# A change to a kernel

A Trainium2 kernel in raw Bass. Each change is traced through the code before it is run; then its result is given, and at the end why.

## The inputs

From the reference program:

~~~python
kernel_name = 'mk_gnn_ffn_d2_gnn_r8_f85f87'
~~~

The reference program's inputs, by name, type and shape:

~~~text
x: float32 [6250, 256]
src: int32 [200000]
dst: int32 [200000]
L0_gnn_W: float32 [256, 8, 32]
L0_gnn_att_src: float32 [8, 32]
L0_gnn_att_dst: float32 [8, 32]
L0_gnn_bias: float32 [256]
L0_ffn_gamma: float32 [256]
L0_ffn_beta: float32 [256]
L0_ffn_Wr: float32 [256, 8]
L0_ffn_br: float32 [8]
L0_ffn_W1: float32 [8, 256, 512]
L0_ffn_b1: float32 [8, 512]
L0_ffn_W2: float32 [8, 512, 256]
L0_ffn_b2: float32 [8, 256]
L1_gnn_W_f: float32 [128, 256]
L1_gnn_W_b: float32 [128, 256]
L1_gnn_bias_param: float32 [256]
L1_ffn_gate_w: float32 [256, 8]
L1_ffn_gate_b: float32 [8]
L1_ffn_w1: float32 [8, 256, 1024]
L1_ffn_b1: float32 [8, 1024]
L1_ffn_w2: float32 [8, 1024, 256]
L1_ffn_b2: float32 [8, 256]
~~~

## The kernel

This version passes the check below. Parts that the changes do not touch are left out, as marked.

~~~python
from contextlib import ExitStack
import concourse.bass as bass
from concourse import mybir
F32 = mybir.dt.float32
BF16 = mybir.dt.bfloat16
I32 = mybir.dt.int32
ALU = mybir.AluOpType
ACT = mybir.ActivationFunctionType
AX = mybir.AxisListType
P = 128
EPS = 1e-5
# ... lines 12 to 24 stand in the diff
FAR_SRC = 64 * P
class Shapes:
    def __init__(self, x, src, gat_W, w1, w2):
        self.N, self.D = x.shape
        self.E = src.shape[0]
        self.H = gat_W.shape[1]
        self.HD = gat_W.shape[2]
        self.NT = -(-self.N // P)
# ... lines 33 to 39 left out
        self.G1 = (2 * self.N + self.NX1 * (TOK1 - 1)) // TOK1
# ... lines 41 to 43 left out
        self.BG = -(-(self.BLOCKS + 1) // P)
        self.PARTS = -(-self.E // P)
        self.PG = -(-self.PARTS // P)
        self.BATCH = -(-(self.BLOCKS + self.NT) // STEPS)
        self.SG = -(-(self.BATCH * STEPS + STEPS) // P)
        self.SUPER = 2 * -(-(self.PARTS + self.N) // (2 * P))
        assert self.ROWS > self.N and self.PG * P <= self.BG * P * (BLK // P)
# ... lines 51 to 56 stand in the diff
        self.nc, self.ctx = nc, ctx
        self.used = []
    def sem(self, name):
        self.used.append(self.nc.alloc_semaphore(name))
        return self.used[-1]
# ... lines 62 to 67 left out
    def sb(self, ctx, name, shape, dt=F32):
        return ctx.enter_context(self.nc.sbuf_tensor(name, shape, dt))
    def ps(self, ctx, name, shape, dt=F32):
        return ctx.enter_context(self.nc.psum_tensor(name, shape, dt))
    def dram(self, name, shape, dt=F32):
        return self.nc.dram_tensor(name, shape, dt, kind="Internal").ap()
class Chain:
    def __init__(self, eng, sem, start=0):
        self.eng, self.sem, self.n = eng, sem, start
    def mark(self, ins):
        ins.then_inc(self.sem, 1)
        self.n = self.n + 1
    def link(self, ins):
        self.mark(ins)
        self.eng.wait_ge(self.sem, self.n)
# ... lines 83 to 86 left out
        self.nc, self.engine, self.row, self.depth, self.lag, self.top = nc, engine, row, depth, lag, top
        self.at = {}
# ... lines 89 to 97 left out
def staged(eng, steps, stages, depth, tables=()):
# ... lines 99 to 121 left out
def rows_of(dram, S):
    full = dram[0:(S.NT - 1) * P, :].rearrange("(i p) d -> p i d", p=P)
    tail = dram[(S.NT - 1) * P:S.N, :]
    return full, tail
def setup(k, S, ins, C, pj):
    nc = k.nc
    ld = k.sem("weights_loaded")
# ... lines 129 to 131 left out
    with ExitStack() as ctx:
# ... lines 133 to 137 left out
        wi = k.sb(ctx, "window_int", [P, S.NT], I32)
# ... lines 139 to 202 left out
def project_nodes(k, S, C, tag, x_res, rhs, n_out, out_sb, xn_all=None, affine=None, zeroed=(), xn_rows=None):
# ... lines 204 to 211 left out
    pj = k.sem(f"{tag}_product_ready")
# ... lines 213 to 220 left out
        sd = k.sb(ctx, f"{tag}_std", [P, GROUP])
# ... lines 222 to 326 left out
                def transpose(j):
                    pe.wait_ge(ln, g * ops + (head + (j + 1) * per_row))
                    if j >= 2:
                        pe.wait_ge(tc, g * GROUP + (j - 1))
                    for c in range(2):
                        last = pe.transpose(pt[:, j % 2, c * P:(c + 1) * P], xn[:, j, c * P:(c + 1) * P],
                                            C.ident[:, :])
                    last.then_inc(tp, 1)
# ... lines 335 to 350 left out
class Projection:
    FIRST = 4
    def __init__(self, k, S, C, T, ctx, x, x_dram):
        self.nc, self.S, self.C, self.T, self.x, self.x_dram = k.nc, S, C, T, x, x_dram
# ... lines 355 to 361 left out
        self.pj = k.sem("gat_product_ready")
# ... lines 363 to 368 left out
        self.sd = k.sb(ctx, "x_std", [P, S.NT])
        self.rs = k.sb(ctx, "x_rstd", [P, S.NT])
    def products(self, k, ctx):
        S = self.S
        self.n_out = S.D + 2 * S.H
        self.xT = k.sb(ctx, "x_T", [P, GROUP, 2, P])
        self.pr = k.sb(ctx, "gat_products", [P, S.NT, self.n_out])
        self.rest = k.sb(ctx, "terms_rest", [P, GROUP, S.H])
# ... lines 377 to 381 left out
        S = self.S
        act.wait_ge(self.xl, 1)
        full, tail = rows_of(self.x_dram, S)
# ... lines 385 to 391 left out
    def statistics(self, dve, n):
        lo, hi = self.half(n)
# ... lines 394 to 398 left out
        dve.nop(nofuse=True)
        for t in range(lo, hi):
            dve.bn_aggr(self.mv[:, t, :], self.st[:, t, :]).then_inc(self.ls, 1)
    def root(self, act, n):
        lo, hi = self.half(n)
        act.wait_ge(self.ls, 2 * hi)
        self.nc.scalar.activation(self.sd[:, lo:hi], self.mv[:, lo:hi, 1], ACT.Sqrt, bias=self.C.eps[:, 0:1]).then_inc(self.rt, 1)
    def scales(self, dve, n):
        lo, hi = self.half(n)
        dve.wait_ge(self.rt, n + 1)
        dve.reciprocal(self.rs[:, lo:hi], self.sd[:, lo:hi]).then_inc(self.rc, 1)
    def normal(self, dve, g):
        if g in (0, self.FIRST):
            dve.wait_ge(self.rc, 1 if g == 0 else 2)
        for t in range(g * GROUP, (g + 1) * GROUP):
            dve.tensor_scalar(self.x[:, t, :], self.x[:, t, :], self.mv[:, t, 0:1], self.rs[:, t:t + 1],
                              ALU.subtract, ALU.mult).then_inc(self.nn, 1)
    def multiply(self, pe, g):
        def transpose(t):
            pe.wait_ge(self.nn, t + 1)
            if t >= 2:
                pe.wait_ge(self.tc, t - 1)
            for c in range(2):
                last = pe.transpose(self.pt[:, t % 2, c * P:(c + 1) * P], self.x[:, t, c * P:(c + 1) * P], self.C.ident[:, :])
            last.then_inc(self.tp, 1)
# ... lines 424 to 435 left out
    def copy(self, act, g):
# ... lines 437 to 442 left out
        for t in range(first, first + GROUP):
# ... lines 444 to 446 left out
            self.nc.scalar.copy(self.pr[:, t, :], self.po[:, t % 2, 0:self.n_out]).then_inc(self.ev, 1)
    def terms(self, dve, g):
        S = self.S
        c = Chain(dve, self.tk, 4 * g)
        at = slice(g * GROUP, (g + 1) * GROUP)
        terms = self.pr[:, at, S.W - 1:S.W - 1 + S.H]
        part = self.C.adst[:, at, :].rearrange("p n (s h) -> p s n h", s=3)
        dve.wait_ge(self.ev, (g + 1) * GROUP)
        c.link(dve.tensor_copy(part[:, 0, :, :], terms))
        c.link(dve.tensor_tensor(self.rest[:, :, :], terms, part[:, 0, :, :], ALU.subtract))
        dve.memset(self.pr[:, at, S.W - 1:S.W], 1.0).then_inc(self.tm, 1)
        c.link(dve.tensor_copy(part[:, 1, :, :], self.rest[:, :, :]))
        c.link(dve.tensor_tensor(self.rest[:, :, :], self.rest[:, :, :], part[:, 1, :, :], ALU.subtract))
        dve.tensor_copy(part[:, 2, :, :], self.rest[:, :, :])
    def store(self, sp, g):
        S = self.S
        a, b = g * GROUP, (g + 1) * GROUP
        sp.wait_ge(self.tm, g + 1)
        sp.dma_start(self.T.h[a * P:b * P, :].rearrange("(i p) d -> p i d", p=P), self.pr[:, a:b, 0:S.W]).then_inc(self.hs, 16)
    def stored(self, sp):
        sp.wait_ge(self.hs, 16 * (self.S.NT // GROUP))
def edge_lists(k, S, ins, T, pj):
    nc = k.nc
    BG = S.BG
# ... lines 471 to 477 stand in the diff
    st = k.sem("edge_lists_stored")
    with ExitStack() as ctx:
        si = k.sb(ctx, "src_int", [P, BG, BLK], I32)
        di = k.sb(ctx, "dst_int", [P, BG, BLK + 2], I32)
        hi_i = k.sb(ctx, "src_hi_int", [P, BG, BLK], I32)
        low = k.sb(ctx, "src_low", [P, BG, BLK])
        val = k.sb(ctx, "edge_code", [P, BG, BLK])
        sf = k.sb(ctx, "src_float", [P, BG, BLK])
# ... lines 486 to 493 stand in the diff
        own = slice(1, 1 + BLK)
# ... lines 495 to 497 left out
        def _(pool):
# ... lines 499 to 504 stand in the diff
            (si[0:rest, full, :], src[at:at + rest * BLK].rearrange("(p e) -> p e", e=BLK)),
            (di[0:rest, full, own], dst[at:at + rest * BLK].rearrange("(p e) -> p e", e=BLK)),
# ... lines 507 to 511 left out
            (di[:, 0:full, 1 + BLK:2 + BLK], cells(BLK, BLK, P, full)),
            (di[0:rest, full, 1 + BLK:2 + BLK], cells(at + BLK, BLK, rest, 1)[:, 0, :]),
# ... lines 514 to 520 stand in the diff
                return dram.rearrange("(g p) c -> p g c", p=P)[:, :, a * BLK:(a + 1) * BLK]
# ... lines 522 to 534 left out
        def _(dve):
# ... lines 536 to 542 stand in the diff
            c.mark(dve.tensor_scalar(flat(hi_i), flat(si), P.bit_length() - 1, None, ALU.arith_shift_right))
# ... lines 544 to 551 stand in the diff
            c.mark(dve.scalar_tensor_tensor(out=val[:, :, :], in0=di[:, :, own], scalar=float(S.NT), in1=hi_i[:, :, :],
# ... lines 553 to 559 left out
            pj.root(act, 0)
# ... lines 561 to 567 stand in the diff
        self.tb = k.sem("count_table_ready")
# ... lines 569 to 573 left out
        self.cr = k.sem("codes_local")
# ... lines 575 to 582 stand in the diff
        self.vr = k.sb(ctx, "part_rows", [P, 2, 2, P])
        self.vx = k.sb(ctx, "rest_rows", [P, self.rest, 2, P])
        self.row = k.sb(ctx, "codes_out", [P, 2, 2 * P], BF16)
        self.rx = k.sb(ctx, "rest_codes_out", [P, self.rest, 2 * P], BF16)
        self.pd = k.ps(ctx, "source_counts_ps", [P, 512])
# ... lines 588 to 590 left out
    def load(self, act):
        act.dma_start(self.hi[:, :], self.T.hi[:, :]).then_inc(self.ld, 16)
        act.dma_start(self.lo[:, :], self.T.lo[:, :]).then_inc(self.ld, 16)
    def rest_at(self, t):
        return range(self.rest) if isinstance(t, int) and t == 1 else ()
    def store(self, sp):
        def put(n, s, row, sem):
            sp.wait_ge(self.tc, n + 1)
            sp.nop(nofuse=True)
            sp.dma_start(self.T.codes[bass.ds(s, 1), :, :].rearrange("a p c -> p (a c)"), row).then_inc(sem, 16)
# ... lines 601 to 605 left out
    def stored(self, sp):
        for m in range(2):
            sp.wait_ge(self.cs[m], 16 * (self.S.G1 // 2))
        sp.wait_ge(self.xs, 16 * self.rest)
# ... lines 610 to 670 left out
    def copy(self, act):
        def stage(i, b, t, first):
# ... lines 673 to 675 left out
            self.nc.scalar.copy(self.row[:, b, :], self.pt[:, 0:2 * P]).then_inc(self.tc, 1)
# ... lines 677 to 685 left out
    def keep(self, dve):
        dve.wait_ge(self.cu, self.steps)
        dve.tensor_scalar(self.C.in_deg[:, :], self.pd[:, 0:self.S.NT], 1.0, None, ALU.add)
def edge_tables(k, S, C, ins, T, pj):
# ... lines 690 to 703 stand in the diff
    ui = k.sem("part_places_ready")
# ... lines 705 to 711 left out
    sg = k.sems("step_rows_gathered", SG)
    sd = k.sem("step_rows_local")
# ... lines 714 to 734 stand in the diff
        sb_i = k.sb(ctx, "step_block_int", [P, SG], I32)
        ss = k.sb(ctx, "step_shared", [P, SG])
        sw = k.sb(ctx, "step_window", [P, SG])
        sw_i = k.sb(ctx, "step_window_int", [P, SG], I32)
        s0 = k.sb(ctx, "step_first_node", [P, SG])
        pe_i = k.sb(ctx, "part_ends_int", [P, 3, PG], I32)
        pe_f = k.sb(ctx, "part_ends", [P, 3, PG])
# ... lines 742 to 746 left out
        uf = k.sb(ctx, "unit_column_sums", [P, 2, NQ + 1])
# ... lines 748 to 764 stand in the diff
            rows, rest = n // PG, n % PG
            lo = -(-max(-first, 0) // P)
# ... lines 767 to 776 left out
        part_loads = [*ends_of(0, PB, pe_i[:, 0, :]), *ends_of(P - 1, PB - 1, pe_i[:, 1, :]),
                      *ends_of(-1, PB, pe_i[:, 2, :]),
# ... lines 779 to 790 stand in the diff
            sp.wait_ge(zr, 1)
            sp.dma_start(T.steps.rearrange("(p f) c -> p (f c)", p=P), zero[:, :]).then_inc(zd, 16)
            sp.wait_ge(bs, 1)
            sp.dma_start(T.window.rearrange("(j p) -> p j", p=P), sw_i[:, :],
                         allow_slow_non_contiguous=True).then_inc(ws, 16)
            sp.wait_ge(us, 16 * PG)
            sp.dma_start(us_r[:, :, :], T.steps[0:NQ * P, :].rearrange("(s p) c -> p s c", p=P),
# ... lines 798 to 816 stand in the diff
            pool.memset(pe_i[:, 0, :], -5).then_inc(io, 1)
# ... lines 818 to 820 left out
            pool.memset(pe_i[0:1, 2, 0:1], -1).then_inc(pd, 1)
            pool.iota(kn_i[:, :], pattern=[[P, NQ]], base=0, channel_multiplier=1).then_inc(io, 1)
            pool.wait_ge(zd, 16)
            pool.wait_ge(ui, 1)
            for j in range(PG):
                pool.indirect_dma_start(
                    out=T.steps[:, :], out_offset=bass.IndirectOffsetOnAxis(ap=pl[:, j:j + 1], axis=0),
                    in_=pv[:, j, :], in_offset=None).then_inc(us, 16)
# ... lines 829 to 842 stand in the diff
            c.link(dve.tensor_copy(kn[:, :], kn_i[:, :]))
            pj.normal(dve, 0)
            pj.statistics(dve, 1)
            dve.wait_ge(ul, 16 * len(part_loads))
            dve.wait_ge(pd, 1)
# ... lines 848 to 850 left out
            c.link(dve.tensor_tensor(pn[:, :], pe_f[:, 1, :], pe_f[:, 2, :], ALU.subtract))
            c.link(dve.tensor_tensor(pn[:, :], pn[:, :], pv[:, :, 1], ALU.add))
# ... lines 853 to 891 stand in the diff
            for g in (3, 4):
                pj.normal(dve, g)
# ... lines 894 to 901 stand in the diff
            dve.wait_ge(uc, 1)
# ... lines 903 to 912 left out
            dve.nop(nofuse=True).then_inc(bi, 1)
# ... lines 914 to 926 left out
        def _(pe):
# ... lines 928 to 948 stand in the diff
            pe.matmul(pg[:, A_SUM:A_SUM + 2 * NQ], C.upper[:, :], steps, start=True, stop=False)
            pe.matmul(pg[:, A_SUM:A_SUM + 2 * NQ], C.ident[:, :], steps, start=False, stop=True)
            pe.matmul(pg[:, A_COL:A_COL + 2 * NQ], C.ones[:, :], steps, start=True, stop=True).then_inc(uc, 1)
            pj.multiply(pe, 5)
            pe.wait_ge(bi, 1)
            pe.matmul(pg[:, A_WIN:A_WIN + NQ], C.ones[0:1, :], ug[0:1, 1, :], start=True, stop=True).then_inc(ub, 1)
            pj.multiply(pe, 6)
        @block.scalar
        def _(act):
# ... lines 958 to 963 left out
            for j in range(SG):
                act.wait_ge(xp, j + 1)
                nc.scalar.copy(sx[:, j, :, :].rearrange("p k t -> p t k"), px[:, :, :]).then_inc(xc, 1)
            pj.copy(act, 5)
            pj.copy(act, 6)
def gat_edges(k, S, C, T, acc):
    nc = k.nc
    H, HD, HW, W, NT = S.H, S.HD, S.HW, S.W, S.NT
    NB = S.BATCH
    RING = 4
    FEATS = W - 1
    TH = TILES * H
    PIECES = 3
    BANKS = 4
    PART = TILES // 4
# ... lines 979 to 981 left out
    wt = k.sem("gat_windows_loaded")
# ... lines 983 to 1000 left out
    eq = k.sem("gat_exponents_ready")
    ex = k.sem("gat_numerators_ready")
    ms = k.sem("gat_messages_ready")
    rp = k.sem("gat_rescale_ready")
    rs = k.sem("gat_window_rescaled")
    sc = k.sem("gat_step_summed")
    ad = k.sem("gat_step_added")
    ch = k.sem("gat_exponent_chain")
    with ExitStack() as ctx:
# ... lines 1010 to 1029 left out
        junk = k.sb(ctx, "gat_junk", [TH, 2, TILES])
# ... lines 1031 to 1037 left out
        pW = k.ps(ctx, "gat_numerators_ps", [P, TILES, H])
# ... lines 1039 to 1046 left out
        def rounds(eng, slot, tail):
            for n in range(RING):
                slot(n, 0, n)
# ... lines 1050 to 1056 stand in the diff
                tab[0:1, bass.ds(first, n)], engines=(engine,), min_val=0, max_val=NT - 1,
                skip_runtime_bounds_check_because="the windows were clamped to their range when they were built")
            return values
        @block.sync
        def _(sp):
            sp.dma_start(tab[:, :], T.window.rearrange("(b k) -> b k", b=1)).then_inc(wt, 16)
# ... lines 1063 to 1106 left out
        def _(act):
# ... lines 1108 to 1120 left out
            def turned_onehots(n, i, a):
# ... lines 1122 to 1124 left out
                flat = oT[:, :, :].rearrange("p t e -> p (t e)")
# ... lines 1126 to 1144 left out
        def _(dve):
# ... lines 1146 to 1164 left out
            def totals(k, i, a):
                b = a % RING
                dve.wait_ge(lg[b], i * 32 + 32)
                dve.wait_ge(xt, k + 1)
                dve.tensor_tensor_scan(run[:, 0, :], fl[:, b, 0, :], pX, NEG_BIG, ALU.add, ALU.max).then_inc(ch, 1)
                dve.tensor_tensor_scan(run[:, 1, ::-1], fl[:, b, 1, ::-1], pXM[:, 0, ::-1], NEG_BIG, ALU.add, ALU.max).then_inc(ch, 1)
                dve.wait_ge(ch, k * CHAIN + 2)
                dve.tensor_scalar(rhs[:, 0, :], tsel[:, :], run[:, 0, P - 1:P], None, ALU.mult)
                dve.tensor_scalar(rhs[:, 1, :], tsel[:, :], run[:, 1, 0:1], None, ALU.mult).then_inc(ct, 1)
# ... lines 1174 to 1186 left out
            def maxima(k, a):
                b = a % RING
                dve.wait_ge(ce, k + 1)
                for n in range(2):
                    dve.tensor_tensor_reduce(out=junk[:, n, :], in0=pH[:, A_CAR + n * TILES:A_CAR + (n + 1) * TILES],
                                             in1=tsel[:, :], scale=1.0, scalar=0.0, op0=ALU.mult, op1=ALU.add,
                                             accum_out=car[:, n:n + 1]).then_inc(ch, 1)
# ... lines 1194 to 1213 left out
            def messages(j, a, n):
                b = a % RING
                if n == 0:
                    dve.wait_ge(ex, j + 1)
                rows = g[:, b, n * PART:(n + 1) * PART, 0:FEATS].rearrange("p t (h c) -> p t h c", c=HW)
                dve.tensor_tensor(rows[:, :, :, 0:HD], rows[:, :, :, 0:HD],
                                  pW[:, n * PART:(n + 1) * PART, :].unsqueeze(3).to_broadcast([P, PART, H, HD]),
                                  ALU.mult).then_inc(ms, 1)
            def window(w):
                return acc[:, bass.ds(w, 1), :].rearrange("p a c -> p (a c)")
            def rescale(j, w):
                dve.wait_ge(rp, j + 1)
                until(dve, ad, j * STEPS)
                rows = window(w)[:, 0:FEATS]
                dve.scalar_tensor_tensor(out=rows, in0=pH[:, A_RES:A_RES + FEATS], scalar=1.0, in1=rows,
                                         op0=ALU.add, op1=ALU.mult).then_inc(rs, 1)
            def add(j, s, w):
                dve.wait_ge(sc, j * STEPS + (s + 1))
                if s:
                    dve.wait_ge(ad, j * STEPS + s)
                else:
                    dve.wait_ge(rs, j + 1)
                dve.tensor_tensor(window(w), window(w), po[:, s % BANKS, 0:W], ALU.add).then_inc(ad, 1)
            def slot(n, i, a):
                chain, now, tail = 1 <= a <= NB, 2 <= a <= NB + 1, 3 <= a <= NB + 2
                h = STEPS // 2
                if now and tail:
                    w = windows(mybir.EngineType.DVE, (n - 3) * STEPS + h, STEPS)
                elif now:
# ... lines 1243 to 1275 stand in the diff
        def _(pe):
            pe.wait_ge(cn, 11)
            pe.transpose(pXM[0:H, 0, :], esel[:, :], C.ident[:, :]).then_inc(cn, 1)
            pe.wait_ge(cn, 13)
            pe.wait_ge(wt, 16)
# ... lines 1281 to 1288 left out
            def turn_terms(k):
# ... lines 1290 to 1292 left out
                pe.transpose(pX, u[:, :], C.ident[:, :]).then_inc(xt, 1)
# ... lines 1294 to 1297 left out
            def move_carries(k, a):
# ... lines 1299 to 1303 left out
                pe.transpose(pH[0:1, A_PREV:A_PREV + H], pp[:, :], C.ident[0:H, 0:H]).then_inc(ce, 1)
            def turn_maxima(k):
                pe.wait_ge(mx, k + 1)
# ... lines 1307 to 1314 stand in the diff
                for t in range(SUB):
                    last = pe.matmul(po[:, s % BANKS, 0:W], o[:, b, s * SUB + t, :], g[:, b, s * SUB + t, :],
                                     start=t == 0, stop=t == SUB - 1)
                last.then_inc(sc, 1)
# ... lines 1319 to 1326 left out
            def slot(n, i, a):
                chain, now, tail = 1 <= a <= NB, 2 <= a <= NB + 1, 3 <= a <= NB + 2
                h = STEPS // 2
                if a < NB:
# ... lines 1331 to 1356 stand in the diff
    nc = k.nc
    NT, H, HD, HW, D = S.NT, S.H, S.HD, S.HW, S.D
# ... lines 1359 to 1364 left out
    with ExitStack() as ctx:
# ... lines 1366 to 1369 left out
        last = NG - 1
# ... lines 1371 to 1374 left out
        def _(sp):
            full, tail = rows_of(x_dram, S)
            sp.wait_ge(xm, 1)
            for g in range(NG):
# ... lines 1379 to 1381 left out
                if g < last:
                    sp.dma_start(x[:, b, :, :], full[:, g * GROUP:(g + 1) * GROUP, :]).then_inc(xl[b], 16)
# ... lines 1384 to 1405 left out
def zero_fill(eng, bufs, zf, sem):
    n = 0
    for buf in bufs:
        flat = buf.rearrange("(p r) d -> p (r d)", p=P)
        for at in range(0, flat.shape[1], ZCOLS):
# ... lines 1411 to 1414 left out
def combine_and_split(k, S, C, T, weight, rows, x_res, z, zb3):
    nc = k.nc
    NG, W = S.NT // GROUP, S.D
# ... lines 1418 to 1428 left out
    pj = k.sem("mid_product_ready")
# ... lines 1430 to 1432 left out
    rr = k.sem("rests_ready")
# ... lines 1434 to 1440 left out
        sd = k.sb(ctx, "mid_std", [P, GROUP])
# ... lines 1442 to 1534 left out
            def add(g):
                for n in range(2):
                    dve.wait_ge(wd, 2 * g + n + 1)
                    if n:
                        dve.wait_ge(xa, 2 * g + n)
                    dve.tensor_tensor(x_res[:, at(g), :], x_res[:, at(g), :], y[:, g % 2, n, :, :], ALU.add).then_inc(xa, 1)
# ... lines 1541 to 1548 left out
            def normal(g):
                dve.wait_ge(rt, g + 1)
                dve.reciprocal(rs[:, :], sd[:, :]).then_inc(rc, 1)
                dve.wait_ge(rc, g + 1)
                for t in tiles(g):
                    j = t % GROUP
                    if g:
                        dve.wait_ge(tp, t + 1 - GROUP)
                    dve.tensor_scalar(xn[:, j, :], x_res[:, t, :], mv[:, j, 0:1], rs[:, j:j + 1],
                                      ALU.subtract, ALU.mult).then_inc(nn, 1)
# ... lines 1559 to 1593 left out
            def transpose(t):
                pe.wait_ge(nn, t + 1)
                if t >= 2:
                    pe.wait_ge(tc, t - 1)
                for c in range(2):
                    last = pe.transpose(pt[:, t % 2, c * P:(c + 1) * P], xn[:, t % GROUP, c * P:(c + 1) * P], C.ident[:, :])
                last.then_inc(tp, 1)
# ... lines 1601 to 1613 left out
    NT, NQ, NC = S.NT, S.SUPER, CHUNKS
# ... lines 1615 to 1652 left out
        py = k.ps(ctx, "back_ps", [P, 512])
# ... lines 1654 to 1828 left out
    NT = S.NT
# ... lines 1830 to 1879 left out
def route(k, S, C, tag, tok, logits, bias, choices, n_exp, capacity, src_of, dst_of, weight, gtab):
    nc = k.nc
    NT, X = S.NT, n_exp
# ... lines 1883 to 1892 left out
    RING = 4
# ... lines 1894 to 1898 left out
        both = k.sb(ctx, f"{tag}_both", [P, NT, X])
# ... lines 1900 to 1906 left out
        zero = k.sb(ctx, f"{tag}_zero", [P, max(NT, X)])
# ... lines 1908 to 1911 left out
        sl = k.sb(ctx, f"{tag}_slot", [P, NT])
# ... lines 1913 to 1916 left out
        hi = k.sb(ctx, f"{tag}_slot_tile", [P, choices, NT])
        lo = k.sb(ctx, f"{tag}_slot_lane", [P, choices, NT])
# ... lines 1919 to 1923 left out
        spare = k.sb(ctx, f"{tag}_spare_row", [P, tiles])
# ... lines 1925 to 1928 left out
        grid = [P, NT, X]
# ... lines 1930 to 2057 left out
    wl = k.sems(f"{tag}_weights_loaded", 2)
# ... lines 2059 to 2075 left out
        px = k.ps(ctx, f"{tag}_turn_ps", [P, 2, 512])
        ph = k.ps(ctx, f"{tag}_hidden_ps", [P, 2, 512])
        py = k.ps(ctx, f"{tag}_out_ps", [P, 2, 512])
# ... lines 2079 to 2188 left out
def combine(k, S, tag, choices, weight, rows, x_res, guard, out):
    nc = k.nc
    NT, D = S.NT, S.D
# ... lines 2192 to 2197 left out
    with ExitStack() as ctx:
# ... lines 2199 to 2211 left out
        def _(dve):
# ... lines 2213 to 2216 left out
            for g in range(parts):
                at = slice(g * GROUP, (g + 1) * GROUP)
                for n in range(choices):
# ... lines 2220 to 2227 left out
                    ins = dve.tensor_tensor(x_res[:, at, :], x_res[:, at, :], v, ALU.add)
# ... lines 2229 to 2241 left out
        def _(sp):
            load(sp)
            if out is not None:
                full, tail = rows_of(out, S)
# ... lines 2246 to 2253 left out
def store_rows(k, S, x_res, out):
    nc = k.nc
    st = k.sem("output_stored")
    with ExitStack() as ctx:
        block = ctx.enter_context(nc.Block())
        @block.sync
        def _(sp):
            full, tail = rows_of(out, S)
# ... lines 2262 to 2264 left out
def gnn_moe_kernel(nc, ins, out):
    S = Shapes(ins["x"], ins["src"], ins["L0_gnn_W"], ins["L0_ffn_W1"], ins["L1_ffn_w1"])
    NT, D, H = S.NT, S.D, S.H
    with ExitStack() as top:
        k = Core(nc, top)
        C, T = Namespace(), Namespace()
        C.ident = k.sb(top, "ident", [P, P])
        C.ones = k.sb(top, "ones", [P, P])
        C.iota = k.sb(top, "iota", [P, P])
        C.upper = k.sb(top, "upper", [P, P])
        C.lower = k.sb(top, "lower", [P, P])
        C.wiota = k.sb(top, "wiota", [P, NT])
        C.eps = k.sb(top, "eps", [P, 1])
        C.one = k.sb(top, "one", [P, 1])
        C.waug = k.sb(top, "w_aug", [P, 2, D + 2 * H])
        C.wfb = k.sb(top, "w_fb", [P, 2, D])
        C.wr = k.sb(top, "w_router", [P, 2, S.NX1])
        C.wg = k.sb(top, "w_gate", [P, 2, S.NX2])
        C.br = k.sb(top, "b_router", [P, S.NX1])
        C.bg = k.sb(top, "b_gate", [P, S.NX2])
        C.gat_bias = k.sb(top, "gat_bias", [P, D])
        C.gnn_bias = k.sb(top, "gnn_bias", [P, D])
        C.gamma = k.sb(top, "gamma", [P, D])
        C.beta = k.sb(top, "beta", [P, D])
        C.in_deg = k.sb(top, "in_deg", [P, NT])
        C.out_deg = k.sb(top, "out_deg", [P, NT])
        C.dinv = k.sb(top, "inv_root_degrees", [P, 2, NT])
        C.vnode = k.sb(top, "vrow_nodes", [P, S.SUPER], I32)
        C.vlocal = k.sb(top, "vrow_local", [P, S.SUPER])
        C.vpart = k.sb(top, "vrow_part", [P, S.SUPER], I32)
        C.vcode = k.sb(top, "vrow_node_code", [P, S.SUPER])
        C.swin = k.sb(top, "super_window", [1, S.SUPER], I32)
        T.h = k.dram("h_rows", [NT * P, S.W])
        T.x = k.dram("residual_rows", [NT * P, D])
        T.zf3 = k.dram("zf_piece_rows", [NT * P, 3 * P], BF16)
        T.gnn = k.dram("gnn_part_rows", [S.BG * P * SUB, 2 * P])
        T.gat = k.dram("gat_block_rows", [S.BG * P, 4 * BLK])
        T.local = k.dram("gat_step_targets", [S.SG * P, BLK], BF16)
# ... lines 2303 to 2310 stand in the diff
        T.y1 = k.dram("moe1_rows_out", [2 * S.ROWS + S.G1 * TOK1, D])
        T.y2 = k.dram("moe2_rows_out", [S.ROWS + S.G2 * TOK2, D])
        wide = k.sb(top, "x_res_wide", [P, NT * S.W])
# ... lines 2314 to 2365 left out
def kernel(**inputs):
# ... lines 2367 to 2371 left out
    for name in _INS:
        a = np.ascontiguousarray(inputs[name])
        arrays["in_" + name] = a
        ins[name] = nc.dram_tensor("in_" + name, a.shape, mybir.dt.from_np(a.dtype), kind="ExternalInput").ap()
# ... lines 2376 to 2380 left out
~~~

## The check

Each version is built for the chip and then run in the instruction-level simulator with its race detector on. The run must end, and the outputs must be finite and agree with the reference within bounds. A version can fail by a data race, a semaphore race, a deadlock, NaN or inf, wrong values, a read of memory that it has not written, or a refusal by the build. The simulator fills memory that was never written with NaN and refuses most reads of bytes that still belong to an earlier tile.

## Change 1, to the kernel above

~~~diff
--- before.py
+++ after.py
@@ -12,13 +12,13 @@
 NEG_BIG = -1.0e38
 CH = 16
 ZCOLS = 1024
-SUB = 2
-STEPS = 8
+SUB = 1
+STEPS = 16
 TILES = STEPS * SUB
 TOK1 = 256
 TOK2 = 512
 GROUP = 7
-BLK = 256
+BLK = 128
 CHUNK = 8
 CHUNKS = P // CHUNK
 FAR_DST = -1000000
@@ -51,6 +51,8 @@
         assert self.NT == GROUP * GROUP
         self.G1 += self.G1 % 2
         self.G2 += self.G2 % 2
+        self.LIST = 2 * self.G1 * CH
+        assert self.LIST >= self.BG * BLK
         assert self.D == 2 * P and self.NT % GROUP == 0
 class Core:
     def __init__(self, nc, ctx):
@@ -471,7 +473,7 @@
     full = S.E // (BLK * P)
     rest = S.BLOCKS - 1 - full * P
     tail = S.E - (S.BLOCKS - 1) * BLK
-    assert full == BG - 1 and 0 < rest < P - 1 and 0 < tail < BLK
+    assert full == BG - 1 and 0 < rest < P - 1 and 0 < tail < BLK and FAR_SRC % P == 0
     pd = k.sem("edge_pads_written")
     ld = k.sem("edge_lists_loaded")
     ch = k.sem("edge_lists_chain")
@@ -486,8 +488,9 @@
         df = k.sb(ctx, "dst_float", [P, BG, BLK])
         fs = k.sb(ctx, "starts_flag", [P, BG, BLK])
         fe = k.sb(ctx, "ends_flag", [P, BG, BLK])
-        hi = k.sb(ctx, "src_hi", [P, BG * BLK], BF16)
-        lo = k.sb(ctx, "src_lo", [P, BG * BLK], BF16)
+        hi = k.sb(ctx, "src_hi", [P, S.LIST], BF16)
+        lo = k.sb(ctx, "src_lo", [P, S.LIST], BF16)
+        listed = slice(0, BG * BLK)
         block = ctx.enter_context(nc.Block())
         src, dst = ins["src"], ins["dst"]
         at = full * P * BLK
@@ -499,6 +502,8 @@
             pool.memset(si[:, full, :], FAR_SRC).then_inc(pd, 1)
             pool.memset(di[:, full, :], FAR_DST).then_inc(pd, 1)
             pool.memset(di[0:1, 0, 0:1], -1).then_inc(pd, 1)
+            pool.memset(hi[:, BG * BLK:S.LIST], float(FAR_SRC // P)).then_inc(pd, 1)
+            pool.memset(lo[:, BG * BLK:S.LIST], 0.0).then_inc(pd, 1)
         loads = [
             (si[:, 0:full, :], src[0:at].rearrange("(g p e) -> p g e", p=P, e=BLK)),
             (di[:, 0:full, own], dst[0:at].rearrange("(g p e) -> p g e", p=P, e=BLK)),
@@ -514,7 +519,7 @@
         ]
         @block.sync
         def _(sp):
-            sp.wait_ge(pd, 3)
+            sp.wait_ge(pd, 5)
             for out, data in loads:
                 sp.dma_start(out, data, allow_slow_non_contiguous=True).then_inc(ld, 16)
             def rows(dram, a):
@@ -536,7 +541,7 @@
             c = Chain(dve, ch)
             def flat(t):
                 return t[:, :, :].rearrange("p g e -> p (g e)")
-            dve.wait_ge(pd, 3)
+            dve.wait_ge(pd, 5)
             dve.wait_ge(ld, 16 * len(loads))
             c.mark(dve.tensor_tensor(fs[:, :, :], di[:, :, own], di[:, :, 0:BLK], ALU.not_equal))
             c.mark(dve.tensor_tensor(fe[:, :, :], di[:, :, own], di[:, :, 2:2 + BLK], ALU.not_equal))
@@ -544,8 +549,8 @@
             c.mark(dve.tensor_scalar(flat(sf), flat(si), float(S.ROWS - 1), None, ALU.min))
             c.mark(dve.tensor_copy(df[:, :, :], di[:, :, own]))
             dve.wait_ge(ch, 3)
-            c.mark(dve.tensor_copy(hi[:, :], flat(hi_i)))
-            c.mark(dve.scalar_tensor_tensor(out=lo[:, :], in0=flat(hi_i), scalar=-float(P), in1=flat(si),
+            c.mark(dve.tensor_copy(hi[:, listed], flat(hi_i)))
+            c.mark(dve.scalar_tensor_tensor(out=lo[:, listed], in0=flat(hi_i), scalar=-float(P), in1=flat(si),
                                             op0=ALU.mult, op1=ALU.add))
             c.mark(dve.scalar_tensor_tensor(out=flat(low), in0=flat(hi_i), scalar=-float(P), in1=flat(si),
                                             op0=ALU.mult, op1=ALU.add))
@@ -561,7 +566,7 @@
 class DenseTables:
     def __init__(self, k, S, C, T, ctx):
         self.nc, self.S, self.C, self.T = k.nc, S, C, T
-        self.steps = S.BG * BLK // CH
+        self.steps = S.LIST // CH
         self.rest = S.SUPER - S.G1
         assert self.steps == 2 * S.G1 and S.G1 % 2 == 0 and self.rest > 0
         self.ld = k.sem("count_lists_loaded")
@@ -575,8 +580,8 @@
         self.tp = k.sem("codes_turned")
         self.tc = k.sem("codes_copied")
         self.cs = k.sems("codes_stored", 2)
-        self.hi = k.sb(ctx, "count_hi", [P, S.BG * BLK], BF16)
-        self.lo = k.sb(ctx, "count_lo", [P, S.BG * BLK], BF16)
+        self.hi = k.sb(ctx, "count_hi", [P, S.LIST], BF16)
+        self.lo = k.sb(ctx, "count_lo", [P, S.LIST], BF16)
         self.io = k.sb(ctx, "count_iota", [P, P, 2], BF16)
         self.ohl = k.sb(ctx, "count_onehot_lo", [P, 2, CH // 2, P, 2], BF16)
         self.ohh = k.sb(ctx, "count_onehot_hi", [P, 2, CH // 2, S.NT, 2], BF16)
@@ -690,14 +695,15 @@
     nc = k.nc
     NB, NQ, SG = S.BLOCKS, S.SUPER, S.SG
     PB, PG, W = S.PARTS, S.PG, S.NT
-    ld = k.sem("block_ends_loaded")
+    NW = S.NT - 1
+    assert BLK == P and NB == PB
     ul = k.sem("part_ends_loaded")
     pd = k.sem("part_pads_written")
     zr = k.sem("zeros_written")
     ch = k.sem("tables_chain")
     io = k.sem("tables_iota")
-    rr = k.sem("step_rows_counted")
-    bp = k.sem("step_rows_spread")
+    wn = k.sem("window_blocks_counted")
+    wt = k.sem("window_blocks_summed")
     bs = k.sem("step_blocks_ready")
     ut = k.sem("part_totals_ready")
     uo = k.sem("part_offsets_ready")
@@ -714,21 +720,17 @@
     sv = k.sem("step_rows_stored")
     xp = k.sem("step_sources_turned")
     xc = k.sem("step_sources_copied")
-    wc = k.sem("step_rows_copied")
+    STORED = ((0, 4), (4, 8), (8, SG))
     with ExitStack() as ctx:
-        d0 = k.sb(ctx, "block_first", [1, NB], I32)
-        d1 = k.sb(ctx, "block_last", [1, NB], I32)
         zero = k.sb(ctx, "tables_zero", [P, 2 * (NQ + 1)])
         pj.products(k, ctx)
-        spare = pj.pr[:, :, :].rearrange("p n c -> p (n c)")
-        spare_at = S.NT * pj.n_out - 6 * NB
-        assert spare_at >= pj.FIRST * GROUP * pj.n_out
-        def spot(n, many=1):
-            return spare[:, spare_at + n * NB:spare_at + (n + many) * NB]
-        gf, gl_f, un, zrow = (spot(n)[0:1, :] for n in range(4))
-        row = spot(4, 2).rearrange("p (a n) -> p a n", a=2)[0:1, :, :]
-        wide = spot(0, 2).rearrange("p (a n) -> p a n", a=2)
-        cmp, junk = spot(2), spot(3)
+        wb = k.sb(ctx, "window_first_node", [P, NW])
+        wl = k.sb(ctx, "window_block_flags", [P, 2, NW, PG])
+        wr = k.sb(ctx, "window_block_counts", [P, 2, NW])
+        wf = k.sb(ctx, "window_first_block", [P, 2, NW + 1])
+        wi = k.sb(ctx, "window_alone", [P, 2, NW])
+        ws_f = k.sb(ctx, "window_first_step", [P, NW])
+        sc = k.sb(ctx, "step_window_flags", [P, 2, SG, NW])
         kn_i = k.sb(ctx, "number_int", [P, NQ], I32)
         kn = k.sb(ctx, "number", [P, NQ])
         sb = k.sb(ctx, "step_block", [P, SG])
@@ -748,17 +750,15 @@
         ug = k.sb(ctx, "unit_sums", [P, 2, NQ])
         w_i = k.sb(ctx, "super_window_int", [P, NQ], I32)
         w_f = k.sb(ctx, "super_window_f", [P, NQ])
-        sr = k.sb(ctx, "step_rows", [P, SG, 4, SUB, P])
+        sr = k.sb(ctx, "step_rows", [P, SG, 4 * BLK])
         sl = k.sb(ctx, "step_local", [P, SG, BLK], BF16)
-        lm = k.sb(ctx, "step_least", [P, SG, 2, SUB])
+        lm = k.sb(ctx, "step_least", [P, SG, 2])
         sx = C.sources
-        pw = k.ps(ctx, "step_rows_ps", [P, 2, 512])
+        pw = k.ps(ctx, "window_blocks_ps", [P, 512])
         pg = k.ps(ctx, "unit_sums_ps", [P, 512])
         px = k.ps(ctx, "step_sources_ps", [P, SUB, P])
         block = ctx.enter_context(nc.Block())
         dst = ins["dst"]
-        half = -(-NB // 2)
-        cuts = [(a, min(a + half, NB)) for a in (0, half)]
         A_OFF, A_SUM, A_COL, A_WIN = 0, 8, 8 + 2 * NQ, 8 + 4 * NQ
         assert A_WIN + NQ <= 512
         def ends_of(first, n, out):
@@ -779,12 +779,6 @@
                       (pe_i[z_row:z_row + 1, 1, z_at:z_at + 1], dst[S.E - 1:S.E].rearrange("(a b) -> a b", a=1))]
         @block.sync
         def _(sp):
-            ends = dst[0:(NB - 1) * BLK].rearrange("(a b e) -> a b e", a=1, e=BLK)
-            last = dst[(NB - 1) * BLK:S.E].rearrange("(a e) -> a e", a=1)
-            sp.dma_start(d0[:, 0:NB - 1], ends[:, :, 0], allow_slow_non_contiguous=True).then_inc(ld, 16)
-            sp.dma_start(d1[:, 0:NB - 1], ends[:, :, BLK - 1], allow_slow_non_contiguous=True).then_inc(ld, 16)
-            sp.dma_start(d0[:, NB - 1:NB], last[:, 0:1]).then_inc(ld, 16)
-            sp.dma_start(d1[:, NB - 1:NB], last[:, S.E - (NB - 1) * BLK - 1:]).then_inc(ld, 16)
             sp.wait_ge(pd, 1)
             for out, data in part_loads:
                 sp.dma_start(out, data, allow_slow_non_contiguous=True).then_inc(ul, 16)
@@ -798,19 +792,19 @@
                          allow_slow_non_contiguous=True).then_inc(ur, 16)
             for g in range(3):
                 pj.store(sp, g)
-            for j in range(SG):
-                sp.wait_ge(sd, j + 1)
-                at = slice(j * P, (j + 1) * P)
-                sp.dma_start(T.local[at, :], sl[:, j, :]).then_inc(sv, 16)
+            for lo, hi in STORED:
+                sp.wait_ge(sd, hi)
+                at = slice(lo * P, hi * P)
+                sp.dma_start(T.local[at, :].rearrange("(j p) e -> p j e", p=P), sl[:, lo:hi, :]).then_inc(sv, 16)
+                sp.dma_start(T.flags[at, :].rearrange("(j p) c -> p j c", p=P),
+                             sr[:, lo:hi, 2 * BLK:4 * BLK]).then_inc(sv, 16)
                 for a in range(2):
-                    sp.dma_start(T.flags.rearrange("(k t) (a e) -> k a t e", t=SUB, a=2)[at, a, :, :],
-                                 sr[:, j, 2 + a, :, :]).then_inc(sv, 16)
-                    sp.dma_start(T.least.rearrange("a (k t) -> k a t", t=SUB)[at, a, :], lm[:, j, a, :],
+                    sp.dma_start(T.least[a, at].rearrange("(j p) -> p j", p=P), lm[:, lo:hi, a],
                                  allow_slow_non_contiguous=True).then_inc(sv, 16)
             for g in range(3, S.NT // GROUP):
                 pj.store(sp, g)
             sp.wait_ge(ws, 16)
-            sp.wait_ge(sv, 16 * 5 * SG)
+            sp.wait_ge(sv, 16 * 4 * len(STORED))
             pj.stored(sp)
         @block.gpsimd
         def _(pool):
@@ -829,14 +823,14 @@
             pool.wait_ge(bs, 1)
             for j in range(SG):
                 pool.indirect_dma_start(
-                    out=sr[:, j, :, :, :].rearrange("p a t e -> p (a t e)"), out_offset=None, in_=T.gat[:, :],
+                    out=sr[:, j, :], out_offset=None, in_=T.gat[:, :],
                     in_offset=bass.IndirectOffsetOnAxis(ap=sb_i[:, j:j + 1], axis=0)).then_inc(sg[j], 16)
         @block.vector
         def _(dve):
             c = Chain(dve, ch)
             dve.memset(zero[:, :], 0.0).then_inc(zr, 1)
-            c.mark(dve.memset(zrow[:, :], 0.0))
-            c.mark(dve.memset(row[:, :, :], 0.0))
+            c.mark(dve.memset(wf[:, :, 0:1], 0.0))
+            c.mark(dve.tensor_scalar(wb[:, :], C.iota[:, 1:NW + 1], float(P), None, ALU.mult))
             c.mark(dve.memset(uf[:, :, :], 0.0))
             c.mark(dve.memset(pv[:, :, :], 1.0))
             dve.wait_ge(io, 4)
@@ -853,39 +847,36 @@
             c.link(dve.tensor_tensor_scan(pc[:, :], zero[:, 0:PG], pn[:, :], 0.0, ALU.add, ALU.add))
             dve.nop(nofuse=True).then_inc(ut, 1)
             pj.scales(dve, 1)
-            dve.wait_ge(ld, 64)
-            shift = P.bit_length() - 1
-            c.mark(dve.tensor_scalar(d0[:, :], d0[:, :], shift, None, ALU.arith_shift_right))
-            c.link(dve.tensor_scalar(d1[:, :], d1[:, :], shift, None, ALU.arith_shift_right))
-            c.mark(dve.tensor_copy(gf[:, :], d0[:, :]))
-            c.link(dve.tensor_copy(gl_f[:, :], d1[:, :]))
-            c.link(dve.tensor_tensor(row[:, 1, 0:NB - 1], gf[:, 1:NB], gl_f[:, 0:NB - 1], ALU.is_equal))
-            c.mark(dve.tensor_scalar(un[:, 0:1], gl_f[:, 0:1], 1.0, None, ALU.add))
-            c.link(dve.tensor_tensor(un[:, 1:NB], gl_f[:, 1:NB], gl_f[:, 0:NB - 1], ALU.subtract))
-            c.link(dve.tensor_tensor(un[:, 1:NB], un[:, 1:NB], row[:, 1, 0:NB - 1], ALU.add))
-            c.link(dve.tensor_tensor_scan(row[:, 0, :], zrow[:, :], un[:, :], 0.0, ALU.add, ALU.add))
-            dve.nop(nofuse=True).then_inc(rr, 1)
+            grid = [P, 2, NW, PG]
+            c.link(dve.tensor_tensor(wl[:, :, :, :], pe_f[:, 0:2, :].unsqueeze(2).to_broadcast(grid),
+                                     wb[:, :].unsqueeze(1).unsqueeze(3).to_broadcast(grid), ALU.is_lt))
+            c.link(dve.tensor_reduce(wr[:, :, :], wl[:, :, :, :], AX.X, ALU.add))
+            dve.nop(nofuse=True).then_inc(wn, 1)
             dve.wait_ge(uo, 1)
             c.link(dve.tensor_tensor(pn[:, :], pc[:, :], pn[:, :], ALU.subtract))
             c.link(dve.tensor_scalar(pl[:, :], pn[:, :], pg[:, A_OFF:A_OFF + 1], None, ALU.add))
             dve.nop(nofuse=True).then_inc(ui, 1)
             pj.normal(dve, 1)
-            for n in range(4):
-                a, (lo, hi) = n // 2, cuts[n % 2]
-                dve.wait_ge(bp, n + 1)
-                dve.tensor_copy(wide[:, a, lo:hi], pw[:, n % 2, 0:hi - lo]).then_inc(wc, 1)
-            dve.wait_ge(wc, 4)
-            for j in range(SG):
-                if j == SG // 2:
-                    pj.normal(dve, 2)
-                    pj.terms(dve, 0)
-                c.link(dve.tensor_scalar(cmp[:, :], wide[:, 0, :], kn[:, j:j + 1], 0.0, ALU.is_le, ALU.add,
-                                         accum_out=sb[:, j:j + 1]))
-                c.link(dve.tensor_tensor_reduce(out=junk[:, :], in0=cmp[:, :], in1=wide[:, 1, :], scale=1.0,
-                                                scalar=0.0, op0=ALU.mult, op1=ALU.add, accum_out=ss[:, j:j + 1]))
+            pj.normal(dve, 2)
+            pj.terms(dve, 0)
+            dve.wait_ge(wt, 1)
+            c.link(dve.tensor_scalar(wf[:, :, 1:NW + 1], pw[:, 0:2 * NW].rearrange("p (a w) -> p a w", a=2), float(PB - P * PG),
+                                     None, ALU.add))
+            c.mark(dve.tensor_tensor(wi[:, 0, :], wf[:, 0, 1:NW + 1], wf[:, 1, 1:NW + 1], ALU.is_equal))
+            c.link(dve.tensor_tensor(wi[:, 1, :], wf[:, 1, 1:NW + 1], wf[:, 1, 0:NW], ALU.is_gt))
+            c.link(dve.tensor_tensor(wi[:, 0, :], wi[:, 0, :], wi[:, 1, :], ALU.mult))
+            c.link(dve.tensor_scalar(wi[:, 0, :], wi[:, 0, :], -1.0, 1.0, ALU.mult, ALU.add))
+            c.link(dve.tensor_tensor_scan(wi[:, 1, :], zero[:, 0:NW], wi[:, 0, :], 0.0, ALU.add, ALU.add))
+            c.link(dve.tensor_tensor(ws_f[:, :], wf[:, 1, 1:NW + 1], wi[:, 1, :], ALU.add))
+            steps = [P, SG, NW]
+            c.link(dve.tensor_tensor(sc[:, 0, :, :], ws_f[:, :].unsqueeze(1).to_broadcast(steps),
+                                     kn[:, 0:SG].unsqueeze(2).to_broadcast(steps), ALU.is_le))
+            c.mark(dve.tensor_reduce(sw[:, :], sc[:, 0, :, :], AX.X, ALU.add))
+            c.link(dve.tensor_tensor(sc[:, 1, :, :], sc[:, 0, :, :], wi[:, 0, :].unsqueeze(1).to_broadcast(steps), ALU.mult))
+            c.link(dve.tensor_reduce(ss[:, :], sc[:, 1, :, :], AX.X, ALU.add))
+            c.link(dve.tensor_tensor(sb[:, :], kn[:, 0:SG], ss[:, :], ALU.subtract))
+            c.link(dve.tensor_scalar(sb[:, :], sb[:, :], float(NB), None, ALU.min))
             c.link(dve.tensor_copy(sb_i[:, :], sb[:, :]))
-            c.link(dve.tensor_tensor(sw[:, :], kn[:, 0:SG], ss[:, :], ALU.subtract))
-            c.link(dve.tensor_scalar(sw[:, :], sw[:, :], float(S.NT - 1), None, ALU.min))
             c.mark(dve.tensor_copy(sw_i[:, :], sw[:, :]))
             c.link(dve.tensor_scalar(s0[:, :], sw[:, :], float(P), None, ALU.mult))
             dve.nop(nofuse=True).then_inc(bs, 1)
@@ -894,8 +885,8 @@
                 pj.terms(dve, g - 2)
             for j in range(SG):
                 dve.wait_ge(sg[j], 16)
-                c.mark(dve.tensor_reduce(lm[:, j, :, :], sr[:, j, 2:4, :, :], AX.X, ALU.min))
-                dve.tensor_scalar(sl[:, j, :], sr[:, j, 1, :, :].rearrange("p t e -> p (t e)"), s0[:, j:j + 1], None,
+                c.mark(dve.tensor_reduce(lm[:, j, :], sr[:, j, 2 * BLK:4 * BLK].rearrange("p (a e) -> p a e", a=2), AX.X, ALU.min))
+                dve.tensor_scalar(sl[:, j, :], sr[:, j, BLK:2 * BLK], s0[:, j:j + 1], None,
                                   ALU.subtract).then_inc(sd, 1)
             pj.terms(dve, 3)
             pj.normal(dve, 5)
@@ -928,21 +919,15 @@
             pj.multiply(pe, 0)
             pe.wait_ge(ut, 1)
             pe.matmul(pg[:, A_OFF:A_OFF + 1], C.upper[:, :], pc[:, PG - 1:PG], start=True, stop=True).then_inc(uo, 1)
-            pe.wait_ge(rr, 1)
-            for n in range(4):
-                a, (lo, hi) = n // 2, cuts[n % 2]
-                if n >= 2:
-                    pe.wait_ge(wc, n - 1)
-                pe.matmul(pw[:, n % 2, 0:hi - lo], C.ones[0:1, :], row[:, a, lo:hi], start=True, stop=True).then_inc(bp, 1)
+            pe.wait_ge(wn, 1)
+            pe.matmul(pw[:, 0:2 * NW], C.ones[:, :], wr[:, :, :].rearrange("p a w -> p (a w)"), start=True, stop=True).then_inc(wt, 1)
             for g in range(1, 5):
                 pj.multiply(pe, g)
             for j in range(SG):
                 pe.wait_ge(sg[j], 16)
                 if j >= 1:
                     pe.wait_ge(xc, j)
-                for t in range(SUB):
-                    last = pe.transpose(px[:, t, :], sr[:, j, 0, t, :], C.ident[:, :])
-                last.then_inc(xp, 1)
+                pe.transpose(px[:, 0, :], sr[:, j, 0:BLK], C.ident[:, :]).then_inc(xp, 1)
             pe.wait_ge(ur, 16)
             steps = us_r[:, :, :].rearrange("p s c -> p (s c)")
             pe.wait_ge(ui, 1)
@@ -1050,7 +1035,7 @@
             with eng.Fori(1, NB // RING) as i:
                 for a in range(RING):
                     slot(i * RING + a, i, RING + a)
-            for n in range(NB, NB + tail):
+            for n in range(NB // RING * RING, NB + tail):
                 slot(n, n // RING, n)
         def windows(engine, first, n):
             _, values = nc.values_load_multi_w_load_instructions(
@@ -1243,33 +1228,36 @@
                     w = [None] * h + list(windows(mybir.EngineType.DVE, (n - 2) * STEPS, h))
                 elif tail:
                     w = windows(mybir.EngineType.DVE, (n - 3) * STEPS + h, h)
-                if chain:
-                    totals(n - 1, i - (1 if a % RING == 0 else 0), a - 1)
                 if tail:
-                    for s in (h, h + 1):
+                    for s in range(h, h + PART):
                         add(n - 3, s, w[s - h])
                 if now:
                     messages(n - 2, a - 2, 0)
                 if tail:
-                    for s in (h + 2, h + 3):
+                    for s in range(h + PART, STEPS):
                         add(n - 3, s, w[s - h])
+                if now:
+                    rescale(n - 2, w[h])
+                if chain:
+                    totals(n - 1, i - (1 if a % RING == 0 else 0), a - 1)
+                if now:
+                    messages(n - 2, a - 2, 1)
                 if chain:
                     carries(n - 1, a - 1)
                 if now:
-                    messages(n - 2, a - 2, 1)
+                    for s in range(0, 2):
+                        add(n - 2, s, w[h + s])
                 if chain:
                     maxima(n - 1, a - 1)
                 if now:
-                    rescale(n - 2, w[h])
+                    for s in range(2, PART):
+                        add(n - 2, s, w[h + s])
                     messages(n - 2, a - 2, 2)
-                    for s in (0, 1):
-                        add(n - 2, s, w[h + s])
-                if now:
                     messages(n - 2, a - 2, 3)
                 if chain:
                     exponents(n - 1, a - 1)
                 if now:
-                    for s in (2, 3):
+                    for s in range(PART, h):
                         add(n - 2, s, w[h + s])
             rounds(dve, slot, 3)
         @block.tensor
@@ -1307,8 +1295,8 @@
                 pe.transpose(pM, run[:, 1, :], C.ident[:, :]).then_inc(mt, 1)
             def scatter(j, a, s):
                 b = a % RING
-                if s % 2 == 0:
-                    pe.wait_ge(ms, j * 4 + (s // 2 + 1))
+                if s % PART == 0:
+                    pe.wait_ge(ms, j * 4 + (s // PART + 1))
                 if s == 0:
                     pe.wait_ge(oc, j + 1)
                 until(pe, ad, j * STEPS + (s + 1 - BANKS))
@@ -1331,26 +1319,33 @@
                     w = windows(mybir.EngineType.PE, n * STEPS, STEPS)
                 if now:
                     factors(n - 2, a - 2)
+                if tail:
+                    for s in range(h + PART, STEPS):
+                        scatter(n - 3, a - 3, s)
                 if chain:
                     turn_terms(n - 1)
-                if tail:
-                    for s in (h + 2, h + 3):
-                        scatter(n - 3, a - 3, s)
+                if now:
+                    for s in range(0, 2):
+                        scatter(n - 2, a - 2, s)
                 if chain:
                     move_totals(n - 1)
                 if now:
-                    for s in (0, 1):
+                    for s in range(2, PART):
                         scatter(n - 2, a - 2, s)
                 if chain:
                     move_carries(n - 1, a - 1)
+                if now:
+                    for s in range(PART, PART + 2):
+                        scatter(n - 2, a - 2, s)
+                if chain:
                     turn_maxima(n - 1)
                 if now:
-                    for s in (2, 3):
+                    for s in range(PART + 2, h):
                         scatter(n - 2, a - 2, s)
                 if a < NB:
                     dst_terms(n, w)
                 if now:
-                    for s in (h, h + 1):
+                    for s in range(h, h + PART):
                         scatter(n - 2, a - 2, s)
             rounds(pe, slot, 3)
 def gat_finish(k, S, C, acc, x_res, x_dram):
@@ -2303,8 +2298,8 @@
         T.flags = k.dram("gat_tile_flags", [S.SG * P * SUB, 2 * P])
         T.least = k.dram("gat_tile_least", [2, S.SG * P * SUB])
         T.window = k.dram("gat_step_windows", [S.SG * P], I32)
-        T.hi = k.dram("source_his", [P, S.BG * BLK], BF16)
-        T.lo = k.dram("source_los", [P, S.BG * BLK], BF16)
+        T.hi = k.dram("source_his", [P, S.LIST], BF16)
+        T.lo = k.dram("source_los", [P, S.LIST], BF16)
         T.steps = k.dram("unit_steps", [(S.SUPER + 1) * P, 2])
         T.codes = k.dram("unit_codes", [S.SUPER, P, 2 * P], BF16)
         T.xn = k.dram("normal_rows", [S.ROWS, D])
~~~

### Trace

1. The diff in order.
   - Constants: SUB 2→1, STEPS 8→16, BLK 256→128. TILES stays 16.
   - Shapes: new `LIST = 2*G1*CH`.
   - `edge_lists`: `hi`/`lo` widened to LIST, two Pool pad memsets, `pd` waits 3→5.
   - `DenseTables`: widths and steps follow LIST.
   - `edge_tables`: the `d0/d1/row/wide` path goes; `wb, wl, wr, wf, wi, ws_f, sc` and semaphores `wn`, `wt` arrive; `pw` becomes one bank; stores run in three chunks.
   - `gat_edges`: remainder range in `rounds`; new DVE and PE slot orders; PART-based `ms` waits.
   - DRAM: `T.hi`, `T.lo` sized by LIST.

2. Sizes. NT = 49 gives N in 6145..6272. The old assert `S.BG*BLK//CH == 2*S.G1` means G1 = 8·BG. Since G1 ≥ 48, N = 6250, NX1 = 8 and E = 200000 is a consistent assumed case, with G1 = 56 and old BG = 7. New: BLOCKS = PARTS = 1563, BG = 13, PG = 13, full = 12, rest = 26, tail = 64, LIST = 1792 ≥ 1664. BATCH = ceil(1612/16) = 101 and SG = ceil(1632/128) = 13. All printed asserts hold in that case, including `PG*P <= BG*P*(BLK//P)`, 1664 ≤ 1664. `STORED` covers 0..13.

3. Are the pad columns 1664..1791 of `hi` and `lo` written before the store? Pool memsets them and raises `pd` to 5. SP waits for 5 before any of its work, and DVE writes only `listed`, which is disjoint. The value 8192/128 = 64 lies outside the 49 high one-hots, so it counts nothing. Both values are exact in bf16. This closes.

4. Window counts. Are the operands of `wl` complete and legal? `pe_f` is used by the linked `pn` operations before it. `wb` and the zero column of `wf` are marked on the chain before `c.link(... kn ...)`. The pattern has three free dims, as `messages` already uses. `wr` is linked before the nop on `wn`, and PE waits for `wn`. The ones matmul writes 96 fp32 columns, inside one 2 KiB bank. DVE waits for `wt` before reading it.

5. Pads in the count: 1664−1563 = 101 slots. Index 0 holds −5, below every 128·w, and `float(PB - P*PG)` = −101 removes them. The fill of index 1 is among the omitted lines, so its value is not established; any value below 128 gives the same count.

6. Does the arithmetic reproduce the old step list? Let F(w) be blocks whose first node is below 128w, and L(w) those whose last node is.
   - Window starts inside block b: F = b+1, L = b, not alone, extra 1. Its first step follows (b, w−1) by one.
   - Window starts exactly at block b: F = L = b and L(w) > L(w−1), extra 0.
   - Empty window: L(w) = L(w−1), extra 1, matching the old `un` difference.
   - w = 1 compares with the zeroed column, so an empty window 0 also counts.
   
   Block = k − extras and window = count of first steps ≤ k, at most 48. Past the end, `min(NB)` selects padding row 1563, which exists in 1664 rows. Real steps are at most 1563+48 = 1611 ≤ 1616.

7. Chain hazards. `wi[:,0]` is marked and the following link waits for both. The scan, the sum, `sc[:,0]`, the reduction and the product are each linked. `sw` is marked before later links, so `sw_i` and `s0` see it. Before `bs`, the final link covers `sw_i`. `zero` is wider than NW, since NQ is about 62.

8. DVE/PE order there. DVE runs normals 1 and 2 and `terms(dve, 0)` before waiting for `wt`. Terms 0 needs `ev` 7, produced from multiply 0, which PE runs first. PE's `wn` matmul needs DVE work placed before `uo`. No cycle shows.

9. Stores. `sd` reaches hi only after each `sl` piece. `lm` precedes it on DVE, whose queue the Trainium skill's PSUM page calls strict FIFO. SP waits for `sd`, and four DMAs per chunk give 16·4·3 = 192, the awaited count. `T.least[a, at]` and the three-dim `T.local` view match their SBUF sides. `sr` is gathered per j on its own `sg[j]`, so its readers are ordered.

10. `rounds`. NB = 101: prologue 0..3, loop 4..99, remainder 100..103. Slot 100 has a < NB and does its loads; its totals use i = 24, a = 99. No batch is skipped or doubled in this helper. Left-out loops on other engines cannot be read.

11. Slot order, middle n, h = 8. Does earlier `rescale(n-2)` deadlock?
    - DVE add(n−3, 8..11) needs scatters from PE's previous slot.
    - PE factors, then scatters 12..15, which need adds 8..11.
    - PE turns terms, then scatters 0,1 of n−2, needing message 0 and adds 12,13.
    - DVE rescale needs factors; totals needs the turned terms; neither needs scatters 0,1.
    - PE moves totals, scatters 2,3, moves carries. DVE carries come after message 1 and need the moved totals.
    - Scatters 4,5 need message 1 and adds 0,1, which DVE issues before maxima. Maxima needs `ce`, already issued by PE.
    - Scatters 6,7 need adds 2,3; exponents follow turned maxima; adds 4..7 follow; scatters 8..11 need messages part 2 and those adds.
    
    No cycle. In the last slot, 103, only tail work remains and adds match scatters.

12. PSUM conflicts. Scatter s reuses bank s%4 after `until(pe, ad, j*STEPS + (s + 1 - BANKS))`, exactly the add four earlier. `rescale` reads `pH`; the printed next `pH` write in move_carries is reached after work that follows totals, issued behind rescale on DVE. `ms` waits at s = 0, 4, 8, 12 ask for parts 1..4, matching PART = 4.

13. Window indices: with now and tail, DVE loads 16 values; `w[s-h]` spans 0..7, `w[h+s]` 8..15, and rescale takes w[8], step 0 of batch n−2. The register demand doubles; the Trainium skill does not say a limit.

14. Space. New tables add about 4992+4992+1544 B; `d0/d1` free 6256 B, and `sr` and `sl` shrink by 2304 B together. Growth is about 3 KB, plus about 3 KB in the window table of `gat_edges`. No total can be formed.

15. Weighing. No certain fault appears. The riskiest change is the reordered rescale and scatter pipeline, closed by the `ct`, `rs` and `ad` waits. Residual risk lies in left-out helpers, registers and space. The forecast is a pass.

Verdict before the run: it passes the check (chance of passing: 73 in 100).

### Result

The version passed the check.

## Why change 1 passed

A near version failed with a data race:

~~~text
PsumBankConflict: PSUM bank conflict (core 0): Activation WRITE(gat_numerators_ps) and the earlier DVE READ(gat_numerators_ps) both use PSUM bank 1, partitions 0-31, and nothing orders them: the earlier instruction is DVE instruction #352 and engine Activation is only synchronized with DVE instructions through #351.
Prior Instruction I-2441 : DVE TensorTensor out=[dt.float32@gat_rows_set+3180:[[16960, 128], [265, 4], [33, 8], [1, 32]]] in=[dt.float32@gat_rows_set+3180:[[16960, 128], [265, 4], [33, 8], [1, 32]], dt.float32@gat_numerators_ps_set+96:[[128, 128], [1, 32], [0, 32]]] op=AluOpType.mult  update:S[gat_messages_ready]++1
[cut]
~~~

From that version to this one:

~~~diff
--- before.py
+++ after.py
@@ -1254,8 +1254,8 @@
                         add(n - 2, s, w[h + s])
                     messages(n - 2, a - 2, 2)
+                    messages(n - 2, a - 2, 3)
                 if chain:
                     exponents(n - 1, a - 1)
                 if now:
-                    messages(n - 2, a - 2, 3)
                     for s in range(PART, h):
                         add(n - 2, s, w[h + s])
~~~

The weakest place is `gat_numerators_ps` (`pW`), a single tile without a batch index. Activation writes it for each batch, and DVE reads it in four parts through `messages`. This version issues `messages(n - 2, a - 2, 2)` and `messages(n - 2, a - 2, 3)` before `exponents(n - 1, a - 1)`. When DVE then signals Activation (likely through `eq`, since the bodies of `exponents` and of the Activation side are left out), that signal also covers the last read of the old numerators.

The near version placed `exponents` between them. Its message names DVE #352, a multiply reading `gat_numerators_ps` at offset 96, which is 12 tiles × 8 heads: part 3, the moved call. Activation was synchronized with DVE only through #351, so its write to PSUM bank 1 was unordered with that read.

The deciding rule is in the message and on the PSUM page alike: two engines on one bank × quadrant must be ordered. The old kernel also had part 3 ahead of `exponents`, and the change keeps that while moving the calls around it. What a chip does with the near version is not run; the PSUM page says a collision raises an error and can corrupt data.

The trace in hindsight. The forecast was right. Steps 11 and 12 carried the schedule: no cycle, and `po` reuse held by `ad`. Neither looked at reuse of `pW`, the place where the near version broke, so step 15's "closed by the `ct`, `rs` and `ad` waits" leaves out the order of message part 3 before `exponents`.

Step 14's sum holds in its assumed case: `wb` 192, `wr` 384, `wf` 392, `wi` 384 and `ws_f` 192 make the 1544 B, so the growth it counts in `edge_tables` is 2968 B. Its table size in `gat_edges` rests on a left-out line, and the sizes of step 2 on an assumed case. The pass settles the doubts of steps 13 and 14 about registers and space, as far as the build goes.

To carry over. When a software-pipelined slot is reordered around a single-buffered PSUM tile, check that every read of the old batch is issued before the instruction whose signal lets the other engine write the next batch.
